# A change to a kernel

A Trainium2 kernel in raw Bass. Each change is traced through the code before it is run; then its result is given, and at the end why.

## The inputs

From the reference program:

~~~python
kernel_name = 'mk_decoder_postln_d2_seqx_r4_1a5188'
~~~

The reference program's inputs, by name, type and shape:

~~~text
x: float32 [8, 256, 256]
ctx_1024: float32 [8, 256, 256]
fside_BxSxS2_0: float32 [8, 256, 256]
mask_Bx1xSxS2_ik1: int32 [8, 1, 256, 256]
mask_Bx1xSxS2_bk0: bool [8, 1, 256, 256]
L0_attn_Wz: float32 [4, 256, 64]
L0_attn_bz: float32 [4, 64]
L0_attn_Wh: float32 [4, 256, 64]
L0_attn_bh: float32 [4, 64]
L0_attn_Wg: float32 [256, 256]
L0_attn_bg: float32 [256]
L0_xattn_Wq: float32 [256, 256]
L0_xattn_bq: float32 [256]
L0_xattn_Wk: float32 [256, 256]
L0_xattn_bk: float32 [256]
L0_xattn_Wv: float32 [256, 256]
L0_xattn_bv: float32 [256]
L0_xattn_Wo: float32 [256, 256]
L0_xattn_bo: float32 [256]
L0_ffn_weight: float32 [256, 256]
L0_ffn_gamma: float32 [256]
L0_ffn_beta: float32 [256]
L1_attn_Wq: float32 [256, 256]
L1_attn_bq: float32 [256]
L1_attn_Wk: float32 [256, 256]
L1_attn_bk: float32 [256]
L1_attn_Wv: float32 [256, 256]
L1_attn_bv: float32 [256]
L1_attn_Wo: float32 [256, 256]
L1_attn_bo: float32 [256]
L1_attn_rel_k: float32 [41, 16]
L1_attn_rel_v: float32 [41, 16]
L1_xattn_Wk: float32 [256, 256]
L1_xattn_bk: float32 [256]
L1_xattn_Wq: float32 [256, 256]
L1_xattn_bq: float32 [256]
L1_xattn_Wv: float32 [256, 256]
L1_xattn_bv: float32 [256]
L1_xattn_Wo: float32 [256, 256]
L1_xattn_bo: float32 [256]
L1_ffn_w_gate: int32 [768, 256]
L1_ffn_w_up: int32 [768, 256]
L1_ffn_w_down: int32 [256, 768]
~~~

## The kernel

This version passes the check below. Parts that the changes do not touch are left out, as marked.

~~~python
from contextlib import ExitStack
import concourse.bass as bass
import numpy as np
from concourse import mybir
F32 = mybir.dt.float32
BF16 = mybir.dt.bfloat16
I32 = mybir.dt.int32
U8 = mybir.dt.uint8
ALU = mybir.AluOpType
ACT = mybir.ActivationFunctionType
AX = mybir.AxisListType
RMAX = bass.bass_isa.ReduceOp.max
RADD = bass.bass_isa.ReduceOp.add
P = 128
B, S, D = 8, 256, 256
H, DH = 16, 16
HID = 768
FT = D // P
TT = S // P
HT = HID // P
REL = 20
NREL = 2 * REL + 1
# ... lines 23 to 25 left out
INV_SCALE = 0.25
VW = 32
WIN = P + 2 * REL
# ... lines 29 to 31 left out
NB = 2 * REL
GRP = 3
NG = (H + GRP - 1) // GRP
COLS = ["bz0", "bz1", "bh0", "bh1", "bg0", "bg1", "x0_bq0", "x0_bq1", "x0_bk0", "x0_bk1",
        "sa_bq0", "sa_bq1", "sa_bk0", "sa_bk1", "x1_bq0", "x1_bq1", "x1_bk0", "x1_bk1",
        "rel_first", "rel_last", "rel_v_last",
        "x0_bv0", "x0_bv1", "sa_bv0", "sa_bv1", "x1_bv0", "x1_bv1"] + [f"head{i}" for i in range(8)]
# ... lines 39 to 41 left out
def ge(eng, sem, value):
    if isinstance(value, int) and value <= 0:
        return
    eng.wait_ge(sem, value)
def hold(eng, sem, value):
    if isinstance(value, int) and value <= 0:
        return
    eng.wait_ge(sem, value)
    eng.nop(nofuse=True)
class Steps:
# ... lines 52 to 58 left out
    def hold(self):
        hold(self.eng, self.sem, self.start + self.n)
# ... lines 61 to 68 left out
def decoder_kernel(nc, xT, ctxT, fside, mask0, mask1, wmats, cols_d, rows_d, gb, gate_up, down,
                   ident_d, rel_win, rel_v_blocks, out, stages=6):
    ctx = ExitStack()
    with ctx:
        def sb(name, shape, dt=F32):
            return ctx.enter_context(nc.sbuf_tensor(name, shape, dt))
# ... lines 75 to 88 left out
        q_heads = sb("q_heads", [P, H // FT, FT, S])
        q_full = sb("q_full", [P, FT, S])
# ... lines 91 to 94 left out
        Pr = sb("Pr", [P, 2, TT, S + REL])
# ... lines 96 to 108 left out
        def col(name):
            i = COLS.index(name)
            return cols[:, i:i + 1]
# ... lines 112 to 122 left out
        skew = nc.dram_tensor("skew_scratch", (B, TT, H, P, EW), F32, kind="Internal").ap()
        band = nc.dram_tensor("band_scratch", (B, TT, H, P, WIN), F32, kind="Internal").ap()
        def batch(t, b):
            return t[:, :, bass.ds(b * S, S)]
        def norm_begin(dve, sem_steps, b, y_ready, y_ready_at, y, with_residual, res_scale=None,
# ... lines 128 to 136 left out
            elif res_scale is not None:
                step(dve.scalar_tensor_tensor(out=y_sb[:, :, :], in0=yv, scalar=res_scale,
                                              in1=x_tok[:, b, :, :], op0=ALU.mult, op1=ALU.add))
            elif with_residual:
                step(dve.tensor_tensor(y_sb[:, :, :], yv, x_tok[:, b, :, :], ALU.add))
# ... lines 142 to 148 left out
            if 2 in parts:
                step.n = first + 1
                step.hold()
# ... lines 152 to 155 left out
                step(dve.tensor_scalar(ve[:, :], mv[:, :, 1], EPS, None, ALU.add))
                step.end()
        def norm_end(dve, rstd_ready, b, xn_ready, free_waits, y=y_sb):
# ... lines 159 to 161 left out
            for t in range(TT):
                last = dve.tensor_scalar(xn[:, t, :], y[:, t, :], mv[:, t, 0:1], rstd[:, t:t + 1],
                                         ALU.subtract, ALU.mult)
            last.then_inc(xn_ready, 1)
        def keep_batch(pool, b, stat, rstd_ready, xn_ready, kept, steps=4):
            pool.wait_ge(stat, steps * (b + 1))
            pool.tensor_tensor(rstd[:, :], ve[:, :], neghalf[:, :], ALU.pow).then_inc(rstd_ready, 1)
            hold(pool, xn_ready, b + 1)
# ... lines 170 to 183 left out
        def project_rows(pe, dst, src, w, bias, done):
            for t in range(TT):
                for k in range(FT):
                    last = pe.matmul(dst[:, t * D:(t + 1) * D], src[:, k, t * P:(t + 1) * P],
                                     w[:, k, :], start=(k == 0), stop=(k == FT - 1 and bias is None))
                if bias is not None:
                    last = pe.matmul(dst[:, t * D:(t + 1) * D], ones[:, :], bias, start=False,
                                     stop=True)
            last.then_inc(done, 1)
        def glu_weights():
            return (dist[:, 0, 0:6, :].rearrange("p h s -> p (h s)").rearrange("p (k n) -> p k n", k=FT),
                    dist[:, 0, 6:12, :].rearrange("p h s -> p (h s)").rearrange("p (k n) -> p k n", k=FT),
                    dist[:, 1, 0:6, :])
# ... lines 197 to 202 left out
        dist = sb("dist", [P, TT, H, S])
        cw0 = sb("cw0", [P, 2, WIN])
        cw1 = sb("cw1", [P, 2, S + REL])
        ones_w = sb("ones_w", [P, S + REL])
        bnd = sb("bnd", [P, TT, H * NB])
        x0 = WMATS.index("x0_Wq")
        bT = w_all_mats[:, x0:x0 + 3, :, :].rearrange("p i k n -> p (i k n)").rearrange("p (g q) -> p g q", q=P)
        w2 = w_all_mats[:, x0 + 3, :, :]
        dv2 = sb("dv2", [GRP * NB, 2, GRP * DH])
        dv = sb("dv", [GRP * NB, GRP * DH])
        rel_rows = sb("rel_rows", [P, NB])
        rel_blocks = sb("rel_blocks", [P, H // FT * NB])
        rel_in = sem("rel_in")
# ... lines 216 to 222 stand in the diff
        kbias = sb("kbias", [P, 4])
        zeros_made = sem("zeros_made")
        skew_zeroed = sem("skew_zeroed")
        with nc.Block(no_gpsimd_drain=True) as block:
            @block.sync
            def _(sp):
                sp.dma_start(x_feat[:, :, 0:S], xT[:, 0:S].rearrange("(k p) n -> p k n", p=P))\
                    .then_inc(loaded_x0, 16)
                for i, n in enumerate(WMATS[:3]):
                    sp.dma_start(W[n][:, :, :], wmats[i].rearrange("(k p) n -> p k n", p=P))\
                        .then_inc(loaded_gru, 16)
                for k in range(FT):
# ... lines 235 to 248 left out
            def _(dve):
# ... lines 250 to 254 left out
                dve.memset(dist[:, 0, :, 0:ZPAD], 0.0).then_inc(zeros_made, 1)
# ... lines 256 to 261 left out
        th, za, zz = q_full, kA, kB
        hb, hh, tg, yT = Sx[:, 0, :, :], Sx[:, 1, :, :], Pr[:, 0, :, 0:S], Pr[:, 1, :, 0:S]
        with nc.Block(no_gpsimd_drain=True) as block:
            @block.tensor
            def _(pe):
# ... lines 267 to 275 left out
                def body(b, head, tail):
# ... lines 277 to 305 left out
            def _(act):
                act.wait_ge(g_half, 1)
                def z_tanh(b):
                    act.wait_ge(gz_mm, b + 1)
                    ge(act, g_zsteps, 2 * (b - 1) + 1)
                    for m in range(FT):
                        last = act.activation(th[:, m, :], bank[0][:, m * S:(m + 1) * S],
                                              ACT.Tanh, bias=hbias[:, m:m + 1], scale=0.5)
                    last.then_inc(g_tanh, 1)
                def body(b, head, tail):
                    if tail:
# ... lines 317 to 319 left out
                        for m in range(FT):
                            last = act.activation(tg[:, m, :], bank[2][:, m * S:(m + 1) * S],
                                                  ACT.Tanh, bias=hbias[:, 2 + m:3 + m], scale=0.5)
# ... lines 323 to 325 left out
                    if tail:
                        hold(act, gx_mm, t + 1)
                        act.activation(batch(x_feat, t),
                                       bank[4][:, :].rearrange("p (f t) -> p f t", f=FT), ACT.Copy)\
# ... lines 330 to 338 left out
            def _(dve):
                dve.wait_ge(loaded_small, 48)
                dve.tensor_scalar(hbias[:, 0:2], cols[:, 0:2], 0.5, None, ALU.mult)
                dve.tensor_scalar(hbias[:, 2:4], cols[:, 4:6], 0.5, None, ALU.mult).then_inc(g_half, 1)
                dve.wait_ge(loaded_x0, 16)
                def body(b, head, tail):
                    if head:
# ... lines 346 to 348 left out
                        dve.tensor_scalar(za[:, :, :], th[:, :, :], -0.5, 0.5, ALU.mult, ALU.add)
                        step(dve.tensor_scalar(zz[:, :, :], th[:, :, :], 0.5, 0.5, ALU.mult, ALU.add))
                        step.wait()
                        dve.wait_ge(gh_mm, b + 1)
                        for m in range(FT):
                            last = dve.scalar_tensor_tensor(
                                out=hb[:, m, :], in0=bank[1][:, m * S:(m + 1) * S],
                                scalar=cols[:, 2 + m:3 + m], in1=zz[:, m, :], op0=ALU.add,
                                op1=ALU.mult)
                        step(last)
                    if tail:
# ... lines 360 to 363 left out
                        step(dve.scalar_tensor_tensor(out=yT, in0=tg, scalar=1.0, in1=hh,
                                                      op0=ALU.add, op1=ALU.mult))
                        step.wait()
                        dve.scalar_tensor_tensor(out=yT, in0=yT, scalar=0.5, in1=batch(x_feat, t),
                                                 op0=ALU.mult, op1=ALU.add).then_inc(g_y, 1)
                        step.end()
                    if head:
                        zstep.wait()
                        ge(dve, gg_mm, b)
                        for m in range(FT):
                            last = dve.tensor_tensor_scan(hh[:, m, :], za[:, m, :], hb[:, m, :], 0.0,
                                                          ALU.mult, ALU.add)
# ... lines 376 to 395 left out
            def _(sp):
                hold(sp, zeros_made, 1)
                for b in range(B):
                    for t in range(TT):
                        sp.dma_start(skew[b, t, :, :, 0:ZPAD].rearrange("h p e -> p h e"),
                                     dist[:, 0, :, 0:ZPAD]).then_inc(skew_zeroed, 16)
                hold(sp, skew_zeroed, 16 * B * TT)
                hold(sp, loaded_w, 16 * (len(WMATS) - 3))
                hold(sp, loaded_c, 16 * FT)
                hold(sp, rel_in, 16 * 2)
        def ffn():
            s_ = lambda n: sem(f"ffn_{n}")
            stat, rstd_ready, xq_ready, part_max, all_max, w_sum, w_all, scaled = (
                s_(n) for n in ("stat", "rstd", "xq", "part_max", "all_max", "w_sum", "w_all", "scaled"))
            gb_in, w_steps, a_steps, r_steps, tern_ready = (
                s_(n) for n in ("gb_in", "w_steps", "a_steps", "r_steps", "ternary"))
# ... lines 412 to 424 left out
            x_aff = dist[:, 0, :, :].rearrange("p h s -> p (h s)").rearrange(
                "p (b t f) -> p b t f", b=B, t=TT)
            W_ = W["ffn"]
            with nc.Block(no_gpsimd_drain=True) as block:
# ... lines 429 to 433 left out
                def _(dve):
                    def statistics(b, stage):
# ... lines 436 to 441 left out
                        elif stage == 1:
                            step.hold()
# ... lines 444 to 446 left out
                        else:
                            step.wait()
                            step(dve.tensor_scalar(ve[:, :], mv[:, :, 1], EPS, None, ALU.add))
                    def normalise(b, following):
                        step = Steps(dve, r_steps, b, 3)
                        for t in range(TT):
                            last = dve.scalar_tensor_tensor(out=y_sb[:, t, :], in0=x_tok[:, b, t, :],
                                                            scalar=mv[:, t, 0:1], in1=norm_gb[:, 0, :],
                                                            op0=ALU.subtract, op1=ALU.mult)
# ... lines 456 to 460 left out
                        for t in range(TT):
                            last = dve.scalar_tensor_tensor(out=x_aff[:, b, t, :], in0=y_sb[:, t, :],
                                                            scalar=rstd[:, t:t + 1], in1=norm_gb[:, 1, :],
                                                            op0=ALU.mult, op1=ALU.add)
# ... lines 465 to 474 left out
                    step(dve.tensor_scalar(wneg, W_[:, :, :], -1.0, None, ALU.mult))
# ... lines 476 to 478 left out
                    dve.tensor_reduce(wst[:, 0:1], absw, AX.XY, ALU.add).then_inc(w_sum, 1)
# ... lines 480 to 493 left out
                    step(dve.tensor_scalar(sc[:, 0:1], wall[:, 0:1], 1.0 / (D * D), 0.7, ALU.mult, ALU.mult))
# ... lines 495 to 497 left out
                    step(dve.tensor_tensor(absw, absw, wmask, ALU.mult))
                    step.wait()
                    dve.tensor_reduce(wst[:, 1:2], absw, AX.XY, ALU.add)
                    dve.tensor_reduce(wst[:, 2:3], wmask, AX.XY, ALU.add).then_inc(w_sum, 1)
# ... lines 502 to 513 left out
                    step(dve.tensor_scalar(sc[:, 3:4], wall[:, 1:2], sc[:, 2:3], None, ALU.mult))
                    dve.wait_ge(all_max, 1)
                    step(dve.tensor_scalar(sc[:, 4:5], pmax[:, 1:2], 1e-8, 1.0 / QMAX, ALU.max, ALU.mult))
                    step.wait()
                    step(dve.reciprocal(sc[:, 5:6], sc[:, 4:5]))
                    step(dve.tensor_scalar(sc[:, 3:4], sc[:, 3:4], sc[:, 4:5], None, ALU.mult))
# ... lines 520 to 533 left out
            qt_mm, y_mm, xt_mm, q_sb, xt_sb, q_steps, n_steps, rstd2, xn_ready, kept = (
                s_(n) for n in ("qt_mm", "y_mm", "xt_mm", "q_sb", "xt_sb", "q_steps", "n_steps", "rstd2",
# ... lines 536 to 538 left out
            with nc.Block(no_gpsimd_drain=True) as block:
                @block.vector
                def _(dve):
                    def body(b, head, tail):
                        step = Steps(dve, q_steps, b, 3)
                        for stage in range(3):
                            if head and stage == 0:
                                step(dve.tensor_scalar(qu, x_aff[:, b, :, :], sc[:, 5:6], QMAX,
                                                       ALU.mult, ALU.min))
                            elif head and stage == 1:
                                step.wait()
                                step(dve.tensor_scalar(qv, qu, -QMAX, MAGIC, ALU.max, ALU.add))
                            elif head:
# ... lines 552 to 567 left out
                def _(act):
                    def body(b, head, tail):
                        if head:
                            act.wait_ge(qt_mm, b + 1)
                            ge(act, y_mm, b)
                            act.activation(q_feat[:, 0, :, :], qt, ACT.Copy).then_inc(q_sb, 1)
                        if tail:
                            t = b - 1
                            hold(act, xt_mm, t + 1)
                            act.activation(batch(x_feat, t),
                                           bank[2][:, :].rearrange("p (f t) -> p f t", f=FT), ACT.Copy)\
# ... lines 579 to 581 left out
                def _(pe):
                    def body(b, head, tail):
                        if head:
                            pe.wait_ge(q_steps, 3 * b + 3)
                            ge(pe, q_sb, b)
# ... lines 587 to 591 left out
                            pe.wait_ge(q_sb, b + 1)
# ... lines 593 to 600 left out
        def swiglu():
            s_ = lambda n: sem(f"glu_{n}")
            g_mm, u_mm, th_sb, prod, h_sb, y_mm, n_steps, rstd2, xn_ready, stored, w_dq, g_steps = (
                s_(n) for n in ("gate_mm", "up_mm", "tanh", "product", "hidden", "y_mm", "n_steps", "rstd2",
# ... lines 605 to 608 left out
            hid = dist[:, 1, 6:12, :]
            PAIRS = HT // 2
            g_banks, u_banks = bank[0:PAIRS], bank[5:5 + PAIRS]
            with nc.Block(no_gpsimd_drain=True) as block:
                @block.tensor
                def _(pe):
                    pe.wait_ge(w_dq, 3)
                    def body(b, head, tail):
                        if head:
# ... lines 618 to 657 left out
                def _(dve):
# ... lines 659 to 661 left out
                    for w_ in (wg, wu, wd):
                        dve.tensor_scalar(w_, w_.bitcast(I32), 1.0 / 127.0, None, ALU.mult).then_inc(w_dq, 1)
                    def body(b, head, tail):
                        if head:
                            for j in range(PAIRS):
# ... lines 667 to 669 left out
                                dve.scalar_tensor_tensor(
                                    out=gt[j % 2], in0=tanh[j % 2], scalar=1.0,
                                    in1=g_banks[j][:, :].rearrange("p (i t) -> p i t", i=2),
                                    op0=ALU.add, op1=ALU.mult).then_inc(prod, 1)
# ... lines 674 to 677 left out
                                dve.scalar_tensor_tensor(
                                    out=hid[:, 2 * j:2 * j + 2, :], in0=gt[j % 2], scalar=0.5,
                                    in1=u_banks[j][:, :].rearrange("p (i t) -> p i t", i=2),
                                    op0=ALU.mult, op1=ALU.mult).then_inc(h_sb, 1)
# ... lines 682 to 693 left out
                def _(sp):
                    with sp.Fori(0, B) as b:
                        hold(sp, xn_ready, b + 1)
                        sp.dma_start(out[b].rearrange("(t p) f -> p t f", p=P), xn[:, :, :])\
                            .then_inc(stored, 16)
                    hold(sp, stored, 16 * B)
        def relative_logits():
            s_ = lambda n: sem(f"rl_{n}")
            q_mm, q_sb, prep = s_("q_mm"), s_("q_sb"), s_("prep")
            r_mm, r_sb = s_("r_mm"), [s_("r_even_sb"), s_("r_odd_sb")]
            r_out = [[s_(f"r_out{h}{t}") for t in range(TT)] for h in range(2)]
            rw = dist[:, :, :, 0:RW]
            HP = H // FT
            def copies(eng, b, mine):
                for m in range(FT):
                    eng.wait_ge(r_mm, TT * (FT * b + m) + mine + 1)
                    ge(eng, r_out[m][mine], 16 * b)
                    src = bank[TT * m + mine][:, 0:HP * NB].rearrange("p (h w) -> p h w", h=HP)
                    for lo, hi, s in ((0, NB, src),
                                      (NB, RW, src[:, :, NB - 1:NB].broadcast_to([P, HP, RW - NB]))):
                        dst = rw[:, mine, HP * m:HP * (m + 1), lo:hi]
                        ins = eng.tensor_copy(dst, s) if mine == 0 else eng.activation(dst, s, ACT.Copy)
                    ins.then_inc(r_sb[mine], 1)
            with nc.Block(no_gpsimd_drain=True) as block:
                @block.vector
                def _(dve):
                    qc = cols[:, COLS.index("sa_bq0"):COLS.index("sa_bq0") + 2]
                    dve.tensor_tensor(dv[:, :], dv2[:, 0, :], dv2[:, 1, :], ALU.subtract)
                    for i in range(HP):
                        dve.tensor_scalar(rel_blocks[:, i * NB:(i + 1) * NB], rel_rows[:, :],
                                          col("rel_first"), col(f"head{i}"), ALU.subtract, ALU.mult)
                    last = dve.tensor_scalar(qb[:, 0:2], qc, INV_SCALE, None, ALU.mult)
                    last.then_inc(prep, 1)
# ... lines 727 to 732 left out
                def _(act):
                    act.wait_ge(prep, 1)
                    def body(b):
                        act.wait_ge(q_mm, b + 1)
                        ge(act, r_mm, FT * TT * b)
                        for m in range(FT):
                            last = act.activation(q_full[:, m, :], bank[7][:, m * S:(m + 1) * S],
                                                  ACT.Identity, bias=qb[:, m:m + 1], scale=INV_SCALE)
                        last.then_inc(q_sb, 1)
# ... lines 742 to 746 left out
                def _(pe):
                    pe.wait_ge(prep, 1)
                    def body(b):
                        project_cols(pe, bank[7], W["sa_Wq"], batch(x_feat, b), q_mm)
                        pe.wait_ge(q_sb, b + 1)
                        for m in range(FT):
                            for t in range(TT):
                                ge(pe, r_sb[t], FT * (b - 1) + m + 1)
                                pe.matmul(bank[TT * m + t][:, 0:HP * NB], q_full[:, m, t * P:(t + 1) * P],
# ... lines 756 to 760 left out
                def _(sp):
                    with sp.Fori(0, B) as b:
                        for c in range(2):
                            for t in range(TT):
                                hold(sp, r_sb[t], FT * b + c + 1)
# ... lines 766 to 769 left out
                    for c in range(2):
                        for t in range(TT):
                            hold(sp, r_out[c][t], 16 * B)
        def attention(name, kind):
            rel = kind == "relative"
            kv = x_feat if rel else c_feat
            wq, wk, wv, wo = (W[f"{name}_W{c}"] for c in "qkvo")
            s_ = lambda n: sem(f"{name}_{n}")
            q_mm, k_mm, v_mm, s_mm, t_mm, pv_mm, back_mm, at_mm, y_mm, xt_mm = (
                s_(n + "_mm") for n in ("q", "k", "v", "s", "t", "pv", "back", "at", "y", "xt"))
            q_sb, k_sb, v_sb, at_sb, xt_sb = (s_(n + "_sb") for n in ("q", "k", "v", "at", "xt"))
            q_split, bv_wide, bias_mm, bias_sb, biased = (
                s_(n) for n in ("q_split", "bv_wide", "bias_mm", "bias_sb", "biased"))
            pt_sb = [s_("pt_even_sb"), s_("pt_odd_sb")]
            ot_sb = [s_("ot_low_sb"), s_("ot_high_sb")]
# ... lines 785 to 792 stand in the diff
                c_sb, ct_mm, ct_sb, w2_mm = (s_(n) for n in ("c_sb", "ct_mm", "ct_sb", "w2_mm"))
                c_out = [[s_(f"c_out{i}{t}") for t in range(TT)] for i in range(2)]
                band_in = [s_(f"band_in{t}") for t in range(TT)]
                d_in = [[s_(f"d_in{c}{t}") for t in range(TT)] for c in range(H // 4)]
            mis = {"q": bank[6], "k": bank[6], "v": bank[7], "at": bank[7], "y": bank[6], "xt": bank[7]}
            if rel:
                T = dict(back=1, normed=2, ct01=3, ct01_sb=4, ct2=4, ct2_sb=5, w2=5, w2_sb=6, at=7, at_sb=8,
                         y=8, stat=9, xn=12, xt=12, xt_sb=13, q=10, k=12)
            else:
                T = dict(back=1, normed=2, at=3, at_sb=4, y=5, stat=6, xn=9, xt=9, xt_sb=10, q=7, k=11)
            OT_LOW = 10
            HP = H // FT
            def stepped(eng, first, body):
# ... lines 806 to 812 left out
            with nc.Block(no_gpsimd_drain=True) as block:
                @block.tensor
                def _(pe):
                    pe.wait_ge(prep, 1)
                    def scores(b, h):
                        ge(pe, s_max, TT * (H * b + h - 1))
                        if h < HP:
                            pe.wait_ge(q_split, HP * b + h + 1)
                        if h % HP == 0:
                            pe.wait_ge(k_sb, FT * b + h // HP + 1)
                        m = h // HP
                        dst = bank[h % 2]
                        for t in range(TT):
                            keys = kA if rel and t == 0 else kB
                            last = pe.matmul(dst[:, t * S:(t + 1) * S],
                                             q_heads[:, h % HP, m, t * P:(t + 1) * P],
# ... lines 829 to 853 left out
                    def turn_back(t, cur):
                        for i in range(2):
                            pe.wait_ge(ot_sb[i], t + 1)
                        pe.wait_ge(k_sb, FT * (t + 2 if cur else B))
# ... lines 858 to 886 left out
                    def tail_steps(t, cur):
                        def turn_attn():
                            pe.wait_ge(attn_ready, t + 1)
# ... lines 890 to 896 left out
                        steps = [(T["back"], lambda: turn_back(t, cur))]
                        if rel:
# ... lines 899 to 904 left out
                    def project_k(b):
                        pe.wait_ge(q_sb, b + 1)
# ... lines 907 to 922 left out
                    def body(b, cur, nxt, tail):
                        steps = tail_steps(b - 1, cur) if tail else []
                        for h in range(H):
                            if cur and h + 2 < H:
# ... lines 927 to 929 left out
                            if cur:
# ... lines 931 to 935 left out
                            if cur and h > 0:
# ... lines 937 to 946 left out
                def _(act):
                    act.wait_ge(prep, 1)
                    def turned(b, h):
                        act.wait_ge(t_mm, H * b + h + 1)
                        ge(act, pv_mm, H * b + h - 1)
                        act.activation(PTs[:, h % 2, :, :],
                                       bank[2 + h % 2][:, :].rearrange("p (k q) -> p k q", k=TT),
                                       ACT.Copy).then_inc(pt_sb[h % 2], 1)
                    def copy_q(b):
                        act.wait_ge(q_mm, b + 1)
                        ge(act, q_split, HP * b)
                        for m in range(FT):
                            last = act.activation(q_full[:, m, :], mis["q"][:, m * S:(m + 1) * S],
                                                  ACT.Identity, bias=qb[:, m:m + 1], scale=INV_SCALE)
                        last.then_inc(q_sb, 1)
                    def copy_ot(b, i):
                        act.wait_ge(pv_mm, H * b + 8 * (i + 1))
                        ge(act, back_mm, b)
                        act.activation(OT[:, i, :], bank[4 + i][:, :], ACT.Copy).then_inc(ot_sb[i], 1)
# ... lines 966 to 971 stand in the diff
                                if rel:
                                    ge(act, c_sb, H * b + h - 1)
                                for i in range(TT):
                                    last = act.activation(Pr[:, h % 2, i, 0:S], Sx[:, h % 2, i, :], ACT.Exp,
                                                          bias=mx[:, h % 2, i:i + 1], scale=-1.0)
                                last.then_inc(p_exp, 1)
                            if tail and h == 0:
                                turned(t, H - 1)
                                copy_ot(t, 1)
                            if cur and h > 0 and (rel or h % 2 == 0):
                                turned(b, h - 1)
                            if cur and h == OT_LOW:
                                copy_ot(b, 0)
                            if nxt and h == T["q"] + 1:
                                copy_q(b + 1)
                            if tail:
                                if rel:
                                    for r, at_step in enumerate((T["ct01_sb"], T["ct01_sb"], T["ct2_sb"])):
                                        if h == at_step:
                                            act.wait_ge(ct_mm, 3 * t + r + 1)
                                            ge(act, w2_mm, t)
                                            act.activation(bT[0:GRP * NB, 4 * r:4 * r + 4, :],
                                                           bank[7 - r % 2][0:GRP * NB, :]
                                                           .rearrange("p (i q) -> p i q", i=4),
                                                           ACT.Copy).then_inc(ct_sb, 1)
                                if h == T["at_sb"]:
                                    act.wait_ge(at_mm, t + 1)
                                    act.activation(aT[:, :, :],
                                                   mis["at"][:, :].rearrange("p (f t) -> p f t", f=FT),
                                                   ACT.Copy).then_inc(at_sb, 1)
                                if h == T["xt_sb"]:
                                    hold(act, xt_mm, t + 1)
                                    act.activation(batch(x_feat, t),
                                                   mis["xt"][:, :].rearrange("p (f t) -> p f t", f=FT),
                                                   ACT.Copy).then_inc(xt_sb, 1)
                    def first():
                        copy_q(0)
                        act.wait_ge(bias_mm, 1)
                        act.activation(bias_rep[:, :], bank[5][:, 0:D], ACT.Copy).then_inc(bias_sb, 1)
                    stepped(act, first, body)
                @block.vector
                def _(dve):
                    qc = cols[:, COLS.index(f"{name}_bq0"):COLS.index(f"{name}_bq0") + 2]
                    last = dve.tensor_scalar(qb[:, 0:2], qc, INV_SCALE, None, ALU.mult)
                    kb = cols[:, COLS.index(f"{name}_bk0"):COLS.index(f"{name}_bk0") + 2]
                    for m in range(FT):
                        if rel:
                            wide = dve.tensor_scalar(aT[:, m, 0:P], ones_w[:, 0:P], col(f"{name}_bv{m}"),
                                                     col("rel_v_last"), ALU.mult, ALU.add)
                        else:
                            wide = dve.tensor_scalar(aT[:, m, 0:P], ones_w[:, 0:P], col(f"{name}_bv{m}"),
                                                     None, ALU.mult)
                    wide.then_inc(bv_wide, 1)
                    if rel:
                        dve.tensor_scalar(kbias[:, 0:2], kb, col("rel_first"), None, ALU.add)
                        dve.tensor_scalar(kbias[:, 2:4], kb, col("rel_last"), None, ALU.add)
                        dve.memset(Pr[:, :, :, S:S + REL], 0.0)
                        last = dve.memset(cw0[:, :, 0:REL], 0.0)
# ... lines 1030 to 1036 stand in the diff
                        dve.tensor_copy(PTs[:, h % 2, :, :],
                                        bank[2 + h % 2][:, :].rearrange("p (k q) -> p k q", k=TT))\
                            .then_inc(pt_sb[0], 1)
                    def cumulate(b, h):
                        dve.wait_ge(p_exp, H * b + h + 1)
                        for t in range(TT):
                            ge(dve, c_out[h % 2][t], 16 * (H // 2 * b + h // 2))
                        for t, (dst, n) in enumerate(((cw0[:, h % 2, REL:WIN], P + REL),
                                                      (cw1[:, h % 2, :], S + REL))):
                            last = dve.tensor_tensor_scan(dst, ones_w[:, 0:n], Pr[:, h % 2, t, 0:n], 0.0,
                                                          ALU.mult, ALU.add)
                        last.then_inc(c_sb, 1)
                    def copy_k(b, m):
                        dve.wait_ge(k_mm, b + 1)
                        ge(dve, s_mm, H * (b - 1) + HP * (m + 1))
                        kp = mis["k"]
                        if rel:
                            edge = P + REL
                            dve.tensor_scalar(kB[:, m, :], kp[:, m * S:(m + 1) * S],
                                              kbias[:, m:m + 1], None, ALU.add)
                            dve.tensor_scalar(kA[:, m, 0:edge], kp[:, m * S:m * S + edge],
                                              kbias[:, m:m + 1], None, ALU.add)
                            last = dve.tensor_scalar(kA[:, m, edge:S], kp[:, m * S + edge:(m + 1) * S],
                                                     kbias[:, 2 + m:3 + m], None, ALU.add)
                        else:
                            last = dve.tensor_scalar(kB[:, m, :], kp[:, m * S:(m + 1) * S],
                                                     kb[:, m:m + 1], None, ALU.add)
                        last.then_inc(k_sb, 1)
                    def copy_v(b):
                        dve.wait_ge(v_mm, b + 1)
                        ge(dve, pv_mm, H * b)
# ... lines 1068 to 1085 stand in the diff
                        ge(dve, at_mm, t)
                        ov = [bank[6 + i][:, :].rearrange("p (h v) -> p h v", h=H) for i in range(TT)]
                        for i in range(TT):
                            last = dve.reciprocal(rl[:, i, :], ov[i][:, :, DH])
                        step(last)
                        step.wait()
                        for i in range(TT):
                            last = dve.tensor_tensor(
                                at[:, i, :].rearrange("p (h d) -> p h d", h=H), ov[i][:, :, 0:DH],
                                rl[:, i, :].unsqueeze(2).broadcast_to([P, H, DH]), ALU.mult)
                        last.then_inc(normed if rel else attn_ready, 1)
                    def add_relative(t):
                        dve.wait_ge(w2_mm, t + 1)
                        dve.wait_ge(normed, t + 1)
                        step = Steps(dve, n_steps, t, 2)
                        step.n = 1
                        w2v = bank[6][:, :].rearrange("p (t h d) -> p t h d", t=TT, h=H)
                        for i in range(TT):
                            last = dve.tensor_tensor(
                                w2[:, i, :].rearrange("p (h d) -> p h d", h=H), w2v[:, i, :, :],
                                rl[:, i, :].unsqueeze(2).broadcast_to([P, H, DH]), ALU.mult)
                        step(last)
                        step.wait()
                        step.end()
                        dve.tensor_tensor(at[:, :, :], at[:, :, :], w2[:, :, :], ALU.add)\
# ... lines 1111 to 1127 stand in the diff
                                        accum_out=mx[:, h % 2, i:i + 1]).then_inc(s_max, 1)
                            if h == 0:
                                if rel and tail:
                                    cumulate(t, H - 1)
                                if cur:
                                    copy_v(b)
                            elif cur:
                                if rel:
                                    cumulate(b, h - 1)
                                elif h % 2 == 1:
                                    turned(b, h - 1)
                            if nxt and h == T["k"] + 1:
                                copy_k(b + 1, 0)
                            if nxt and h == H - 1:
                                copy_k(b + 1, 1)
                            if tail:
                                if h == T["normed"]:
                                    normalise(t)
                                if rel and h == T["w2_sb"]:
                                    add_relative(t)
                                if h == T["stat"]:
                                    dve.wait_ge(biased, t + 1)
                                for part in range(3):
                                    if h == T["stat"] + part:
                                        norm_begin(dve, stat, t, y_mm, t + 1, mis["y"], True, parts=(part,))
# ... lines 1153 to 1160 stand in the diff
                def _(pool):
                    def stage(b):
                        if isinstance(b, int):
                            ge(pool, v_mm, b)
# ... lines 1165 to 1194 stand in the diff
                    def stores(b, load_next):
                        for h in range(H):
                            hold(sp, c_sb, H * b + h + 1)
                            for t, src in enumerate((cw0[:, h % 2, :], cw1[:, h % 2, P - REL:S + REL])):
                                sp.dma_start(band[b, t, h, :, :], src).then_inc(c_out[h % 2][t], 16)
                            if h % 4 == 3:
                                load_next(b, h // 4)
                        for i in range(2):
                            for t in range(TT):
                                hold(sp, c_out[i][t], 16 * H // 2 * (b + 1))
                        hold(sp, ct_mm, 3 * b)
                        for t in range(TT):
                            sp.dma_start(bnd[:, t, :].rearrange("p (h j) -> p h j", h=H), banded(b, t))\
                                .then_inc(band_in[t], 16)
                    load(0)
                    stores(0, lambda b, c: load(1, c))
                    with sp.Fori(1, B - 1) as b:
                        stores(b, lambda b, c: load(b + 1, c))
                    stores(B - 1, lambda b, c: None)
                @block.sync
# ... lines 1215 to 1221 stand in the diff
                            sp.dma_start(mask_i[:, :, :], mask0[b].rearrange("(t p) k -> p t k", p=P))\
# ... lines 1223 to 1229 stand in the diff
                        def load(b, only=None):
                            for c in range(H // 4) if only is None else (only,):
                                if only is not None:
                                    hold(sp, s_max, TT * (H * (b - 1) + 4 * c + 4))
                                for t in range(TT):
                                    first, width = (REL, P + REL) if t == 0 else (0, P + REL)
                                    lo = 0 if t == 0 else P - REL
                                    src = skewed(b, t, 4 * c, first, width)
# ... lines 1238 to 1244 stand in the diff
                            g, u, d = glu_weights()
                            for i, w_ in enumerate((g, u)):
                                sp.dma_start(w_.bitcast(I32), gate_up[i].rearrange("(k p) n -> p k n", p=P))\
                                    .then_inc(glu_in, 16)
                            sp.dma_start(d.bitcast(I32), down.rearrange("(k p) n -> p k n", p=P))\
                                .then_inc(glu_in, 16)
                        load(0)
                        with sp.Fori(1, B) as b:
                            load(b)
                        if kind == "mask":
                            hold(sp, glu_in, 16 * 3)
        def sublayer(run, *args):
# ... lines 1257 to 1260 left out
        if stages >= 2:
            sublayer(attention, "x0", "bias")
# ... lines 1263 to 1273 left out
        with nc.Block(no_gpsimd_drain=True) as block:
            @block.sync
            def _(sp):
# ... lines 1277 to 1279 left out
                hold(sp, stored, 16 * B)
# ... lines 1281 to 1283 left out
def lay_out(x, ctx_1024, fside_BxSxS2_0, mask_Bx1xSxS2_ik1, mask_Bx1xSxS2_bk0, w):
# ... lines 1285 to 1291 left out
    col = {}
    row = {}
    for short, long in (("x0", "L0_xattn"), ("sa", "L1_attn"), ("x1", "L1_xattn")):
        for c in "qkvo":
            mats[f"{short}_W{c}"] = mat(w[f"{long}_W{c}"])
        for c in "qkv":
            col[f"{short}_b{c}0"], col[f"{short}_b{c}1"] = halves(w[f"{long}_b{c}"])
        row[f"{short}_bo"] = w[f"{long}_bo"]
    col["bz0"], col["bz1"] = halves(w["L0_attn_bz"].reshape(-1))
    col["bh0"], col["bh1"] = halves(w["L0_attn_bh"].reshape(-1))
    col["bg0"], col["bg1"] = halves(w["L0_attn_bg"])
    for i in range(8):
        col[f"head{i}"] = (np.arange(P) // DH == i).astype(np.float32)
    rel_k, rel_v = w["L1_attn_rel_k"], w["L1_attn_rel_v"]
    col["rel_first"] = np.tile(rel_k[0], P // DH)
    col["rel_last"] = np.tile(rel_k[-1], P // DH)
    col["rel_v_last"] = np.tile(rel_v[-1], P // DH)
# ... lines 1309 to 1313 left out
    return {
# ... lines 1315 to 1318 left out
        "cols": np.stack([col[n] for n in COLS], 1), "rows": np.concatenate([row[n] for n in ROWS])[None],
# ... lines 1320 to 1323 left out
def kernel(x, ctx_1024, fside_BxSxS2_0, mask_Bx1xSxS2_ik1, mask_Bx1xSxS2_bk0, **w):
# ... lines 1325 to 1330 left out
    for name in _INS:
        a = np.ascontiguousarray(data[name])
        arrays[f"in_{name}"] = a
        args.append(nc.dram_tensor(f"in_{name}", a.shape, mybir.dt.from_np(a.dtype),
                                   kind="ExternalInput").ap())
    args.append(nc.dram_tensor("out_x", (B, S, D), F32, kind="ExternalOutput").ap())
# ... lines 1337 to 1340 left out
~~~

## The check

Each version is built for the chip and then run in the instruction-level simulator with its race detector on. The run must end, and the outputs must be finite and agree with the reference within bounds. A version can fail by a data race, a semaphore race, a deadlock, NaN or inf, wrong values, a read of memory that it has not written, or a refusal by the build. The simulator fills memory that was never written with NaN and refuses most reads of bytes that still belong to an earlier tile.

## Change 1, to the kernel above

~~~diff
--- before.py
+++ after.py
@@ -216,7 +216,7 @@
         glu_in = sem("glu_in")
         bias = sb("bias", [P, TT, S])
         bias_f = sb("bias_f", [P, TT, S])
-        mask_f = sb("mask_f", [P, TT, S])
+        bias_next = sb("bias_next", [P, TT, S])
         mask_i = sb("mask_i", [P, TT, S], I32)
         mask_b = sb("mask_b", [P, TT, S], U8)
         qb = sb("qb", [P, FT])
@@ -785,8 +785,8 @@
             v_staged, s_max, p_exp = s_("v_staged"), s_("s_max"), s_("p_exp")
             n_steps, stat, rstd_ready, xn_ready, kept = (
                 s_(n) for n in ("norm_steps", "stat", "rstd", "xn", "kept"))
-            attn_ready, bias_built, bias_in, mask_in, mask_built, prep = (
-                s_(n) for n in ("attn", "bias_built", "bias_in", "mask_in", "mask_built", "prep"))
+            attn_ready, bias_made, bias_built, bias_in, mask_in, mask_built, prep = (
+                s_(n) for n in ("attn", "bias_made", "bias_built", "bias_in", "mask_in", "mask_built", "prep"))
             if rel:
                 normed = s_("normed")
                 dist_zeroed = s_("dist_zeroed")
@@ -966,6 +966,11 @@
                     def body(b, cur, nxt, tail):
                         t = b - 1
                         for h in range(H):
+                            if cur and h == 0 and not rel:
+                                ge(act, s_max, TT * H * b)
+                                act.wait_ge(bias_made, b + 1)
+                                act.activation(bias[:, :, :], bias_next[:, :, :], ACT.Copy)\
+                                    .then_inc(bias_built, 1)
                             if cur:
                                 act.wait_ge(s_max, TT * (H * b + h + 1))
                                 ge(act, t_mm, H * b + h - 1)
@@ -1030,7 +1035,7 @@
                     last.then_inc(prep, 1)
                     dve.wait_ge(prep, 1)
                     if rel:
-                        dve.memset(dist[:, :, :, :], 0.0).then_inc(dist_zeroed, 1)
+                        dve.memset(dist[:, 0, :, P + REL:S], 0.0).then_inc(dist_zeroed, 1)
                     def turned(b, h):
                         dve.wait_ge(t_mm, H * b + h + 1)
                         ge(dve, pv_mm, H * b + h - 1)
@@ -1068,18 +1073,6 @@
                         dve.tensor_copy(vv[:, :, :, 0:DH],
                                         mis["v"][:, :].rearrange("p (t h d) -> p t h d", t=TT, h=H))\
                             .then_inc(v_sb, 1)
-                    def build_bias(b):
-                        ge(dve, s_max, TT * H * b)
-                        if kind == "bias":
-                            dve.wait_ge(mask_built, b + 1)
-                            dve.wait_ge(bias_in, 16 * (b + 1))
-                            dve.tensor_tensor(bias[:, :, :], mask_f[:, :, :], bias_f[:, :, :],
-                                              ALU.add).then_inc(bias_built, 1)
-                        else:
-                            dve.wait_ge(mask_in, 16 * (b + 1))
-                            dve.tensor_scalar(bias[:, :, :], mask_b[:, :, :], 0.0, -1e10 * INV_SCALE,
-                                              ALU.is_equal, ALU.mult).then_inc(bias_built, 1)
-                        dve.wait_ge(bias_built, b + 1)
                     def normalise(t):
                         step = Steps(dve, n_steps, t, 2 if rel else 1)
                         dve.wait_ge(back_mm, t + 1)
@@ -1111,17 +1104,18 @@
                             .then_inc(attn_ready, 1)
                     def body(b, cur, nxt, tail):
                         t = b - 1
-                        if cur and not rel:
-                            build_bias(b)
                         for h in range(H):
                             if cur:
                                 if rel and h % 4 == 0:
                                     for i in range(TT):
                                         dve.wait_ge(d_in[h // 4][i], 16 * (b + 1))
+                                if not rel and h < 2:
+                                    dve.wait_ge((bias_made, bias_built)[h], b + 1)
                                 ge(dve, p_exp, H * b + h - 1)
                                 hold(dve, s_mm, H * b + h + 1)
                                 for i in range(TT):
-                                    add = dist[:, i, h, :] if rel else bias[:, i, :]
+                                    add = (dist[:, i, h, :] if rel else
+                                           bias_next[:, i, :] if h == 0 else bias[:, i, :])
                                     dve.tensor_tensor_reduce(
                                         out=Sx[:, h % 2, i, :], in0=bank[h % 2][:, i * S:(i + 1) * S],
                                         in1=add, scale=-1.0, scalar=3e38, op0=ALU.add, op1=ALU.min,
@@ -1153,8 +1147,15 @@
                                 if h == T["xn"]:
                                     norm_end(dve, rstd_ready, t, xn_ready, [(xt_mm, t), (kept, t)])
                     def first():
-                        for m in range(FT):
-                            copy_k(0, m)
+                        copy_k(0, 0)
+                        dve.wait_ge(q_sb, 1)
+                        for i in range(HP):
+                            dve.tensor_scalar(q_heads[:, i, :, :], q_full[:, :, :], col(f"head{i}"), None,
+                                              ALU.mult).then_inc(q_split, 1)
+                            if i == 1:
+                                copy_k(0, 1)
+                        if rel:
+                            dve.wait_ge(dist_zeroed, 2)
                     stepped(dve, first, body)
                     dve.wait_ge(kept, B)
                 @block.gpsimd
@@ -1165,30 +1166,49 @@
                         else:
                             hold(pool, v_mm, b)
                         pool.tensor_copy(v_src[:, :, :], batch(kv, b)).then_inc(v_staged, 1)
+                    def make_bias(b):
+                        if rel:
+                            return
+                        hold(pool, bias_built, b)
+                        hold(pool, s_max, TT * (H * (b - 1) + 1))
+                        hold(pool, mask_in, 16 * (b + 1))
+                        if kind == "bias":
+                            pool.tensor_scalar(bias_next[:, :, :], mask_i[:, :, :], 0.0, -1e30,
+                                               ALU.is_equal, ALU.mult).then_inc(mask_built, 1)
+                            hold(pool, bias_in, 16 * (b + 1))
+                            hold(pool, mask_built, b + 1)
+                            pool.tensor_tensor(bias_next[:, :, :], bias_next[:, :, :], bias_f[:, :, :],
+                                               ALU.add).then_inc(bias_made, 1)
+                        else:
+                            pool.tensor_scalar(bias_next[:, :, :], mask_b[:, :, :], 0.0, -1e10 * INV_SCALE,
+                                               ALU.is_equal, ALU.mult).then_inc(bias_made, 1)
+                    def add_biases(b):
                         if isinstance(b, int) and b == 0:
                             pool.wait_ge(bias_sb, 1)
                         for i in range(TT):
                             last = pool.tensor_tensor(x_tok[:, b, i, :], x_tok[:, b, i, :], bias_rep[:, :],
                                                       ALU.add)
                         last.then_inc(biased, 1)
-                        if kind == "bias":
-                            hold(pool, bias_built, b)
-                            hold(pool, mask_in, 16 * (b + 1))
-                            pool.tensor_scalar(mask_f[:, :, :], mask_i[:, :, :], 0.0, -1e30,
-                                               ALU.is_equal, ALU.mult).then_inc(mask_built, 1)
                     def split_q(b):
                         hold(pool, q_sb, b + 1)
                         for i in range(HP):
                             hold(pool, s_mm, H * (b - 1) + HP + i + 1)
                             pool.tensor_scalar(q_heads[:, i, :, :], q_full[:, :, :], col(f"head{i}"), None,
                                                ALU.mult).then_inc(q_split, 1)
+                    if rel:
+                        pool.memset(dist[:, 1, :, 0:P - REL], 0.0).then_inc(dist_zeroed, 1)
                     for b in range(2):
                         stage(b)
-                        split_q(b)
+                        make_bias(b)
+                        if b > 0:
+                            split_q(b)
+                        add_biases(b)
                     with pool.Fori(2, B) as b:
                         keep_batch(pool, b - 2, stat, rstd_ready, xn_ready, kept)
                         stage(b)
+                        make_bias(b)
                         split_q(b)
+                        add_biases(b)
                     keep_batch(pool, B - 2, stat, rstd_ready, xn_ready, kept)
                     keep_batch(pool, B - 1, stat, rstd_ready, xn_ready, kept)
                 def store_bands(sp, load):
@@ -1215,7 +1235,7 @@
                 def _(sp):
                     if kind == "bias":
                         def load(b):
-                            hold(sp, bias_built, b)
+                            hold(sp, bias_made, b)
                             sp.dma_start(bias_f[:, :, :], fside[b].rearrange("(t p) k -> p t k", p=P))\
                                 .then_inc(bias_in, 16)
                             hold(sp, mask_built, b)
@@ -1223,7 +1243,7 @@
                                 .then_inc(mask_in, 16)
                     elif kind == "mask":
                         def load(b):
-                            hold(sp, bias_built, b)
+                            hold(sp, bias_made, b)
                             sp.dma_start(mask_b[:, :, :], mask1[b].rearrange("(t p) k -> p t k", p=P))\
                                 .then_inc(mask_in, 16)
                     else:
@@ -1238,7 +1258,6 @@
                                     sp.dma_start(dist[:, t, 4 * c:4 * c + 4, lo:lo + width], src)\
                                         .then_inc(d_in[c][t], 16)
                     if rel:
-                        hold(sp, dist_zeroed, 1)
                         store_bands(sp, load)
                     else:
                         if kind == "mask":
~~~

### Trace

1. Hunks, in order.
- SBUF: `mask_f` becomes `bias_next`, with the same shape [P, TT, S] and dtype.
- Semaphores: `bias_made` is added.
- ACT body: at h==0, not rel, `bias_next` is copied to `bias`, incrementing `bias_built`.
- DVE: the `dist` memset shrinks to `dist[:, 0, :, P + REL:S]`.
- DVE: `build_bias` is removed, head 0 adds `bias_next`, and heads 1 to 15 add `bias`.
- DVE `first`: q_heads for batch 0 are split there, two of the eight between the two `copy_k` calls; rel waits `dist_zeroed` 2.
- Pool: `make_bias`, `add_biases`, a memset of `dist[:, 1, :, 0:P - REL]`, and no `split_q(0)`.
- SP: loads hold on `bias_made`; the `dist_zeroed` hold is gone.

2. Coverage of `dist` in the relative sublayer. P + REL = 148 and P - REL = 108. The load writes, for t=0, lo=0 width 148, so columns 0..147; for t=1, lo=108 width 148, so 108..255. The memsets write t=0 columns 148..255 and t=1 columns 0..107. The four regions tile [2, 16, 256] exactly and are disjoint. Could a score read a column that still holds old logits? Every column has a writer in this block, so no.

3. Order of those writes. SP no longer holds `dist_zeroed`, so load(0) may run beside both memsets, but on other bytes. DVE waits `dist_zeroed` 2 at the end of `first` and `d_in[h // 4][i]` before each group of heads. One increment comes from DVE and one from Pool, unordered, but the only wait asks for the sum of both, so no partial set of increments can satisfy it. Earlier DMA reads of `dist` in `relative_logits` end at `hold(sp, r_out[c][t], 16 * B)` in a previous block. Later loads for b>=1 rewrite only the loaded columns, so the zeros persist.

4. The q split on DVE for batch 0. `copy_k(0, 0)` waits k_mm 1, then `dve.wait_ge(q_sb, 1)` covers q_full from ACT. Eight `tensor_scalar` ops write q_heads[0..7], each incrementing q_split, so PE's `wait_ge(q_split, h + 1)` for b=0 is met in head order by one engine. The operands are SBUF F32 with a [P,1] scalar, legal on DVE.

5. Can Pool's q_split increments for b=1 mix with DVE's eight? Pool holds q_sb 2; ACT's `copy_q(1)` first waits q_split 8. Pool therefore increments only after 8, and PE's wait for 9 is met only by Pool. Overwriting q_heads[i] waits s_mm 8+i+1, the last read of that slot (m=1), which itself follows DVE's write through PE. WAR on q_full: `copy_q(1)` waits for all eight DVE reads.

6. Delaying `copy_k(0, 1)` past two split ops: does PE stall forever or read kB[:, 1] early? Scores for h<8 use m=0 and wait k_sb 1; h==8 waits k_sb 2. DVE needs only q_sb to reach `copy_k(0, 1)`, with its s_mm threshold 0 for b=0. PE's score writes go to banks 0 and 1 while DVE reads bank 6. A later reuse of bank 6 for q of batch 1 comes at h=7 or 10, after s_max values that DVE posts only after `first`. PE lines 907 to 922 are not printed, but this order does not need them.

7. `make_bias`, b=0, kind "bias". The holds on bias_built 0 and s_max -30 are skipped; mask_in 16 is held. Pool writes bias_next from mask_i, incrementing mask_built to 1; holds bias_in 16 and mask_built 1; adds bias_f in place; bias_made becomes 1. The hold on mask_built is the completion wait that the Trainium skill asks for between dependent Pool instructions. All operands are SBUF. Kind "mask" writes once, from U8 mask_b.

8. Consumers for b=0. DVE h==0 waits bias_made 1 and reads bias_next. ACT waits bias_made 1, copies to `bias`, and bias_built becomes 1. DVE h==1 waits bias_built 1. Both readers of bias_next only read. Heads 2 to 15 follow the h=1 wait on the same engine.

9. Middle trip, b=3. Pool's `make_bias(3)` holds bias_built 3 (ACT's copy of batch 2 done) and s_max 2*(16*2+1)=66 (both halves of batch 2's head 0 done), so both readers of bias_next are finished. ACT waits s_max 2*16*3=96, all of batch 2's reads of `bias`, before overwriting. ACT itself already waited for 96 at h=15 of batch 2, so that wait cannot stall. Last trip b=7: bias_made 8 and bias_built 8 are both consumed; the tail body has cur false and skips the copy.

10. SP feedback. bias_f is rewritten after bias_made b, when Pool's add is complete. mask_i is rewritten after mask_built b, and mask_b after bias_made b. One DMA per semaphore is outstanding, so the multiples of 16 stay unambiguous.

11. The waits removed with `build_bias`: the s_max guard moved to ACT, mask_in and bias_in to Pool, and the final bias_built wait to DVE h==1. `mask_built` keeps its SP and Pool waiters.

12. Deadlock check. Batch b's start needs `make_bias(b)`, which follows `keep_batch(b-2)` on Pool. Its stat and xn come from DVE's tail in body b-1 (h=6 to 9 in the non-relative case). v_mm b, bias_built b and the s_max threshold also come from body b-1 or earlier. `split_q(b)` needs q_sb b+1 and s_mm up to 16b, all from body b-1. `add_biases(b)` now comes after it; DVE wants biased t+1 only in body t+1 at T["stat"], after that trip. For b=0, `add_biases(0)` waits bias_sb 1 from ACT's `first`, which depends on neither Pool's later work nor the bias. No cycle appears.

13. Values: (mask==0)*-1e30 + bias_f is the same arithmetic as before, and ACT Copy only moves it. `add_biases` touches x_tok[:, b] while DVE reads x_tok[:, b-1], disjoint. Space does not change. The extra semaphores depend on unprinted allocation in `sublayer`; three more at most, with no printed line showing a limit reached.

14. Weighing: no printed line leaves an access unordered. The riskiest new access is Pool's rewrite of bias_next while ACT and DVE still read it; it is closed by `hold(pool, bias_built, b)` together with `hold(pool, s_max, TT * (H * (b - 1) + 1))`. The two-engine q_split is closed by ACT's `ge(act, q_split, HP * b)`. The forecast is a pass.

Verdict before the run: it passes the check (chance of passing: 86 in 100).

### Result

The version passed the check.

## Why change 1 passed

A near version failed with a data race:

~~~text
RaceCondition: Single-core race (core 0)
READ(bias_next) without proper synchronization with prior op WRITE(bias_next) which is Pool instruction #36, but this READ is only synchronized with Pool instructions through #32.
Prior Instruction I-2798 :  PL TensorScalarPtr out=[dt.float32@bias_next_set:[[512, 128], [1, 512]]] in=[dt.int32@mask_i_set:[[512, 128], [1, 512]], 0, -1000000000000000000000000000000] op0=AluOpType.is_equal reverse0=False op1=AluOpType.mult reverse1=False apply_transpose=False is_tensor_scalar_addr=False is_scalar_tensor_tensor=False is_tensor_tensor_scan=False negate_second_output=False  update:S[x0_mask_built]++1
[cut]
~~~

From that version to this one:

~~~diff
--- before.py
+++ after.py
@@ -1171,4 +1171,5 @@
                             return
                         hold(pool, bias_built, b)
+                        hold(pool, s_max, TT * (H * (b - 1) + 1))
                         hold(pool, mask_in, 16 * (b + 1))
                         if kind == "bias":
~~~

The weak place is the reuse of `bias_next`. It has two readers on other engines per batch: ACT's copy into `bias`, and DVE's head 0, which adds `bias_next[:, i, :] if h == 0`. `hold(pool, bias_built, b)` covers only ACT, because `bias_built` is incremented by ACT's copy alone. Of the bias semaphores, DVE's head 0 waits only for `bias_made`, and it may come after that copy. The near version therefore let Pool's mask step for the next batch start while DVE's head 0 of the previous one was still unread or in progress.

The message fits: the prior write is Pool's `TensorScalarPtr` into `bias_next`, updating `x0_mask_built`, and the read is synchronised with Pool only through #32, not #36. The cut message does not name the reader, but the code leaves only DVE's head 0: ACT's copy is ordered by `bias_made` and `bias_built`, and Pool's own add waits for `mask_built`.

The added line, `hold(pool, s_max, TT * (H * (b - 1) + 1))`, waits for both increments that DVE's two head-0 reductions post: 2 for b=1, 66 for b=3. With `bias_built`, both readers are then finished before Pool writes. The rule, that a writer must be ordered after every earlier reader of a reused buffer, here by a wait, comes from the code and the message. The run without that line is the only one showing the race; a chip run is not run.

The trace in hindsight. The forecast was right, and for the real cause. Step 9 decided it: it names both readers of `bias_next`, recounts 2*(16*2+1)=66, and step 14 picks the very line that the near version lacks.

Step 7 is false in "the completion wait that the Trainium skill asks for between dependent Pool instructions": the skill asks for it where a different core wrote the partitions. Here both instructions start at partition 0, so each core reads its own; that page does not ask for the hold there, and no run shown leaves it out.

Step 11 is false in "`mask_built` keeps its SP and Pool waiters": before the change its waiters were SP and DVE's `build_bias`. The DVE wait went with `build_bias`, and Pool's `hold(pool, mask_built, b + 1)` is new.

Step 6 leaned on omitted PE lines, and step 13 on omitted semaphore allocation. The pass settles, for the simulator, the split `q_split` producers and the smaller memsets.

To carry over. When a staging buffer gains a second reader on another engine, check that the next writer waits, directly or through another engine's waits, for each reader's completion, since here the copy's semaphore says nothing about the direct read.
